# Four-direction selective-scan block with attention and FP8 feed-forward

A Trainium2 kernel in raw Bass, and a series of changes to it. Each change is traced through the code, then its result is given.

The kernel loops over eight images, and each of the five engines runs its own instruction stream with hand-placed semaphores. An image passes through five phases: loading and transposing tokens with normalisation statistics, a 3x3 convolution as nine shifted matmuls, a selective scan over four directions in eight chunks of 512 positions, gating with the output projection, and attention followed by an FP8 feed-forward. Phase buffers such as `xtok`, `qx` and `fin` are carved from one SBUF tensor, `arena`, and all matmul results pass through the eight PSUM banks of `ps`. Within a phase, counting semaphores order producers and consumers; between phases `rendezvous` drains every engine and counts `phase_done`.

## The inputs

The reference program's inputs, by name, type and shape:

~~~text
x: float32 [8, 64, 64, 96]
L0_conv_in_proj_w: float32 [384, 96]
L0_conv_conv_w: float32 [192, 1, 3, 3]
L0_conv_conv_b: float32 [192]
L0_conv_x_proj_weight: float32 [4, 38, 192]
L0_conv_dt_projs_weight: float32 [4, 192, 6]
L0_conv_dt_projs_bias: float32 [4, 192]
L0_conv_A_logs: float32 [768, 16]
L0_conv_Ds: float32 [768]
L0_conv_ln_w: float32 [192]
L0_conv_ln_b: float32 [192]
L0_conv_out_proj_w: float32 [96, 192]
L1_attn_Wqkv: float32 [96, 288]
L1_attn_bqkv: float32 [288]
L1_attn_Wff: float32 [96, 96]
L1_attn_bff: float32 [96]
L1_ffn_W1: float32 [384, 96]
L1_ffn_b1: float32 [384]
L1_ffn_W2: float32 [96, 384]
L1_ffn_b2: float32 [96]
~~~

## The kernel

This version passes the check below. Parts that the changes do not touch are left out, as marked.

~~~python
from contextlib import ExitStack
import concourse.bass as bass
import numpy as np
from concourse import mybir
F32 = mybir.dt.float32
F16 = mybir.dt.float16
F8 = mybir.dt.float8e5
ALU = mybir.AluOpType
ACT = mybir.ActivationFunctionType
AX_X = mybir.AxisListType.X
P = 128
B, H, W, D = 8, 64, 64, 96
L = H * W
DI, NS, RANK, K = 192, 16, 6, 4
DLO, DHI = 128, DI - 128
T = 512
NCH = L // T
GD = P // NS
NBLK = DI // 32
NSTEP = DI // GD // 2
NGRP = 2 * NSTEP
K_ORDER = (0, 2, 1, 3)
ROWS = T // W
TT = L // P
QT = T // P
WP = W + 2
FF = 4 * D
FM = FF // P
HEADS = 6
EPS_GN, EPS_LN = 1e-5, 1e-5
XCLAMP = 30.0
NPH = 5
N_LOADS = 27
N_PREP = 6 + 27
ENGINES = 5
def build(nc, io, out, nb=B):
    ctx = ExitStack()
    with ctx:
        def sb(name, shape, dt=F32):
            return ctx.enter_context(nc.sbuf_tensor(name, shape, dt))
        def sem(name):
            return ctx.enter_context(nc.semaphore(name))
# ... lines 43 to 68 left out
        w1q = sb("w1q", [D, FF], F8)
        w2q = sb("w2q", [P, FM, D], F8)
        b1q8 = sb("b1q8", [P, FM], F8)
        b1q = sb("b1q", [P, FM])
        b2q8 = sb("b2q8", [P, D], F8)
        b2q = sb("b2q", [P, D])
# ... lines 75 to 80 left out
        ARENA = 19200
        arena = sb("arena", [P, ARENA])
        ps = ctx.enter_context(nc.psum_tensor("ps", [P, 8, T], F32))
        def bank(i):
            return ps[:, i, :]
        class Carve:
            def __init__(self):
                self.at = 0
            def __call__(self, n, rows=P):
                v = arena[0:rows, self.at:self.at + n]
                self.at += n
                assert self.at <= ARENA, self.at
                return v
        w_loaded, w_prep, w_fold, w_foldc = sem("w_loaded"), sem("w_prep"), sem("w_fold"), sem("w_foldc")
        w_act, passed = sem("w_act"), sem("passed")
        phase_done = sem("phase_done")
        x_loaded, xpose, xt_copied, gn_stat, gn_mean = sem("x_loaded"), sem("xpose"), sem("xt_copied"), sem("gn_stat"), sem("gn_mean")
        gn_v, gn_std, gn_nb, gn_nb2 = sem("gn_v"), sem("gn_std"), sem("gn_nb"), sem("gn_nb2")
        conv_done, conv_silu, u_placed = sem("conv_done"), sem("conv_silu"), sem("u_placed")
        pre_filled, relu_done, e_done, sq_done, ln_done = sem("pre_filled"), sem("relu_done"), sem("e_done"), sem("sq_done"), sem("ln_done")
        t_done, m_done, delta_done, du_done, bc_copied = sem("t_done"), sem("m_done"), sem("delta_done"), sem("du_done"), sem("bc_copied")
        p_loaded = sem("p_loaded")
        bc_ready, decay_ready, drive_ready, scan_done = sem("bc_ready"), sem("decay_ready"), sem("drive_ready"), sem("scan_done")
        state_saved, weighted, summed, y_added = sem("state_saved"), sem("weighted"), sem("summed"), sem("y_added")
        d_dup, d_shift, d_y, d_mean, d_cen, d_sq, d_var = (sem("d_" + n) for n in ("dup", "shift", "y", "mean", "cen", "sq", "var"))
        d_std, d_rs, d_yn, d_aff, d_z, d_sz, d_g, d_out, d_x1 = (
            sem("d_" + n) for n in ("std", "rs", "yn", "aff", "z", "sz", "g", "out", "x1"))
        e_v, e_v1, e_sqr, e_sd, e_xa, e_sm, e_smc = (sem("e_" + n) for n in ("v", "v1", "sqr", "sd", "xa", "sm", "smc"))
        e_tp, e_tc, e_at, e_x2 = (sem("e_" + n) for n in ("tp", "tc", "at", "x2"))
        f_tp, f_qx, f_h, f_y16, f_h16, f_qh, f_o, f_o16, f_s16, f_fin, stored = (
            sem("f_" + n) for n in ("tp", "qx", "h", "y16", "h16", "qh", "o", "o16", "s16", "fin", "stored"))
        block = ctx.enter_context(nc.Block())
        def wait_apart(eng, s, value):
            eng.wait_ge(s, value)
            eng.sem_inc(passed, 1)
        def rendezvous(eng, b, ph):
            eng.drain().then_inc(phase_done, 1)
            wait_apart(eng, phase_done, b * (NPH * ENGINES) + (ph + 2) * ENGINES)
        xT_img = xT[:, :].rearrange("p (h w) -> p h w", w=WP)
        cv = Carve()
        xtok = cv(TT * D).rearrange("p (t d) -> p t d", d=D)
        gst = cv(NCH * 6, D).rearrange("p (c s) -> p c s", s=6)
        gmv = cv(2, D)
        gsm = cv(8, D)
        cvw = Carve()
        w_in = cvw(2 * DI, D)
        w_cw = cvw(9 * DI, D).rearrange("p (t d) -> p t d", d=DI)
        w_dx = cvw(K * DI, RANK).rearrange("p (k d) -> p k d", d=DI)
        w_dt = cvw(K * DI, RANK).rearrange("p (k d) -> p k d", d=DI)
        w_1 = cvw(FF, D)
        w_2 = cvw(FM * D).rearrange("p (m d) -> p m d", d=D)
        w_b1 = cvw(FM)
        w_b2 = cvw(D)
        DUPW = ROWS * 2 * W + 72
# ... lines 135 to 144 left out
        RDA, RH, RW = 3, 2, 4
# ... lines 146 to 173 left out
        qx = cv(T // 4, D).bitcast(F8)
        y16 = [cv(T // 2).bitcast(F16) for _ in range(FM)]
        h16 = [cv(T // 2).bitcast(F16) for _ in range(FM)]
        qh = [cv(T // 4).bitcast(F8) for _ in range(FM)]
        o16 = cv(QT * D // 2).bitcast(F16).rearrange("p (q d) -> p q d", d=D)
        s16 = cv(QT * D // 2).bitcast(F16).rearrange("p (q d) -> p q d", d=D)
        fin = cv(QT * D).rearrange("p (q d) -> p q d", d=D)
        x_dram = io["x"].rearrange("b (t p) d -> b p t d", p=P)
        out_dram = out.rearrange("b (c q p) d -> b p c q d", p=P, q=QT)
        def rotated(tile, rows, pitch, start):
            return tile[rows, bass.ds(start, ROWS * pitch)].rearrange("p (r s) -> p r s", s=pitch)[:, :, 0:W]
        def seq_rows(ap, r0):
            return ap.rearrange("p (w h) -> p h w", h=H)[:, bass.ds(r0, ROWS), :]
        STEPS = [(i, j) for i in range(4) for j in range(3)]
        SUMS = {}
# ... lines 189 to 191 left out
        def group(s, a):
            i, j = STEPS[s]
            return (2 * j + a) * 4 + i
        class Chunk:
            def __init__(self, b, kk, c, first=False):
                self.b, self.kk, self.c, self.first = b, kk, c, first
                self.k = K_ORDER[kk]
                self.rev, self.dir = self.k >= 2, self.k % 2
                self.r0 = DHI * self.dir
                self.t0 = ((NCH - 1 - c) if self.rev else c) * T
                self.par = None
                self.early = isinstance(c, int) and kk == 0 and c < 2
            def n(self, per, local):
                return self.b * (K * NCH * per) + (self.kk * NCH + self.c) * per + local
            def saved(self, local):
                return self.b * (K * (NCH - 1) * NSTEP) + self.kk * (NCH - 1) * NSTEP + local
        def chunks(eng, b, body, pre):
            def at(kk, c, par, first=False):
                ch = Chunk(b, kk, c, first)
                ch.par = par
                return ch
            pre(at(0, 0, 0, True))
            for kk in range(K):
                body(at(kk, 0, 0, kk == 0), at(kk, 1, 1), 0)
                with eng.Fori(0, (NCH - 2) // 2) as m:
                    body(at(kk, m * 2 + 1, 1), at(kk, m * 2 + 2, 0), 1)
                    body(at(kk, m * 2 + 2, 0), at(kk, m * 2 + 3, 1), 1)
                body(at(kk, NCH - 1, 1), at(kk + 1, 0, 0) if kk + 1 < K else None, 2)
        @block.sync
        def _(sp):
            loads = [(ident, "ident"), (gmat, "gmat"), (spread[:].rearrange("p i m -> p (i m)"), "spread"),
                     (gather[:].rearrange("p i m -> p (i m)"), "gather"), (hmask, "hmask"),
                     (w_in, "w_in"), (w_cw.rearrange("p t d -> p (t d)"), "cw"),
                     (w_dx.rearrange("p k d -> p (k d)"), "w_dx"), (w_dt.rearrange("p k d -> p (k d)"), "w_dt"),
                     (xw_lo[:, :, 2 * P:], "xbc_lo"), (xw_hi[:, :, 2 * P:], "xbc_hi"),
                     (dtb[:].rearrange("p a k -> p (a k)"), "dtb"), (negA[:].rearrange("p k g -> p (k g)"), "alog"),
                     (dsk[:].rearrange("p a k -> p (a k)"), "dsk"), (cb, "cb"), (lnw, "lnw"), (lnb, "lnb"),
                     (wo[:, 0, :], "wo_lo"), (wo[0:DHI, 1, :], "wo_hi"), (wqkv, "wqkv"), (wqt, "wqt"), (wff, "wff"),
                     (bff[D:D + 1, :], "bff"), (w_1, "w1t"), (w_2.rearrange("p m d -> p (m d)"), "w2t"),
                     (w_b1, "b1"), (w_b2, "b2")]
            assert len(loads) == N_LOADS
            for dst, name in loads:
                sp.dma_start(dst if isinstance(dst, bass.AP) else dst[:, :], io[name]).then_inc(w_loaded, 16)
            sp.sem_inc(stored, 16)
            sp.drain().then_inc(phase_done, 1)
            sp.wait_ge(phase_done, ENGINES)
            def load_x(sp, b):
                for c in range(NCH):
                    sp.dma_start(xtok[:, c * QT:(c + 1) * QT, :], x_dram[bass.ds(b, 1), :, c * QT:(c + 1) * QT, :].rearrange("o p t d -> p (o t) d"))\
                        .then_inc(x_loaded, 16)
            with sp.Fori(0, nb) as b:
                load_x(sp, b)
                wait_apart(sp, x_loaded, (b * 2 + 1) * (16 * NCH))
                rendezvous(sp, b, 0)
                rendezvous(sp, b, 1)
                def pre(ch):
                    if not ch.early:
                        wait_apart(sp, bc_ready, ch.n(NSTEP, -NSTEP))
                    q = packed[ch.par]
                    sp.wait_ge(delta_done, ch.n(2, 1))
                    sp.dma_start(q[0:64, 0, :], dl[0][0:64, :]).then_inc(p_loaded, 16)
                    sp.dma_start(q[0:64, 1, :], dl[0][64:128, :]).then_inc(p_loaded, 16)
                    sp.wait_ge(du_done, ch.n(2, 1))
                    sp.dma_start(q[64:128, 0, :], du[0][0:64, :]).then_inc(p_loaded, 16)
                    sp.dma_start(q[64:128, 1, :], du[0][64:128, :]).then_inc(p_loaded, 16)
                    sp.wait_ge(delta_done, ch.n(2, 2))
                    r = slice(ch.r0, ch.r0 + DHI)
                    sp.dma_start(q[0:64, 2, :], dl[1][r, :]).then_inc(p_loaded, 16)
                    sp.wait_ge(du_done, ch.n(2, 2))
                    sp.dma_start(q[64:128, 2, :], du[1][r, :]).then_inc(p_loaded, 16)
                chunks(sp, b, lambda ch, nx, kind: pre(nx) if nx else None, pre)
                rendezvous(sp, b, 2)
                load_x(sp, b)
                wait_apart(sp, x_loaded, (b * 2 + 2) * (16 * NCH))
                rendezvous(sp, b, 3)
                with sp.Fori(0, NCH) as c:
                    sp.wait_ge(f_fin, b * NCH + c + 1)
                    sp.dma_start(out_dram[bass.ds(b, 1), :, bass.ds(c, 1), :, :].rearrange("o p c q d -> p (o c q) d"), fin)\
                        .then_inc(stored, 16)
                wait_apart(sp, stored, b * (16 * NCH) + 16 * NCH + 16)
                rendezvous(sp, b, 4)
        @block.gpsimd
        def _(pool):
            pool.memset(xT[:, :], 0.0).then_inc(w_prep, 1)
            pool.memset(avg[:, :], 1.0 / DI).then_inc(w_prep, 1)
            pool.memset(c30[:, :], XCLAMP).then_inc(w_prep, 1)
            pool.memset(one[:, :], 1.0).then_inc(w_prep, 1)
            pool.memset(eps5[:, :], EPS_GN).then_inc(w_prep, 1)
            pool.memset(xw_hi[:, :, 0:2 * P], 0.0).then_inc(w_prep, 1)
            pool.wait_ge(w_loaded, 16 * N_LOADS)
            for t in range(9):
                pool.tensor_tensor(wconv[:, t, 0:DLO], w_in[:, 0:DLO], w_cw[:, t, 0:DLO], ALU.mult).then_inc(w_prep, 1)
                for z in range(2):
                    pool.tensor_tensor(wconv[:, t, DLO + z * DHI:DLO + (z + 1) * DHI], w_in[:, DLO:DI], w_cw[:, t, DLO:DI],
                                       ALU.mult).then_inc(w_prep, 1)
            pool.drain().then_inc(phase_done, 1)
            pool.wait_ge(phase_done, ENGINES)
            with pool.Fori(0, nb) as b:
                rendezvous(pool, b, 0)
                rendezvous(pool, b, 1)
                def softplus_part(ch, z):
                    pool.wait_ge(sq_done, ch.n(2, z + 1))
                    pool.tensor_tensor(t_q[:, :], t_e[:, :], t_q[:, :], ALU.subtract).then_inc(t_done, 1)
                def times_u(ch, z):
                    pool.wait_ge(delta_done, ch.n(2, z + 1))
                    if not ch.first:
                        pool.wait_ge(p_loaded, ch.n(96, 0))
                    uu = u_lo[:, ch.dir, bass.ds(ch.t0, T)] if z == 0 else u_hi[:, bass.ds(ch.t0, T)]
                    pool.tensor_tensor(du[z][:, :], dl[z][:, :], uu, ALU.mult).then_inc(du_done, 1)
                def pre(ch):
                    for z in range(2):
                        softplus_part(ch, z)
                        times_u(ch, z)
                def body(ch, nx, kind):
                    for s in range(NSTEP):
                        pool.wait_ge(scan_done, ch.n(NGRP, 2 * s + 2))
                        if s == 0:
                            pool.wait_ge(bc_copied, ch.n(2, 2))
                        if not (ch.first and s < RW):
                            pool.wait_ge(summed, ch.n(NSTEP, s - RW + 1))
                        pool.tensor_tensor(wgt[s % RW], hst[s % RH], c_rep[ch.par].unsqueeze(1).to_broadcast([P, 2, T]),
                                           ALU.mult).then_inc(weighted, 1)
                        if nx:
                            if s in (3, 7):
                                softplus_part(nx, s // 4)
                            if s in (5, 9):
                                times_u(nx, s // 6)
                chunks(pool, b, body, pre)
                rendezvous(pool, b, 2)
                with pool.Fori(0, NCH) as r:
                    n = b * NCH + r
                    pool.wait_ge(d_aff, n * 2 + 2)
                    pool.wait_ge(d_sz, n * 2 + 2)
                    pool.tensor_tensor(yv[0], sqv[0], zv[0], ALU.mult).then_inc(d_g, 1)
                    pool.tensor_tensor(yv[1], sqv[1], zv[1], ALU.mult).then_inc(d_g, 1)
                rendezvous(pool, b, 3)
                rendezvous(pool, b, 4)
        @block.scalar
        def _(act):
            act.wait_ge(w_loaded, 16 * N_LOADS)
            act.activation(negA[:], negA[:], ACT.Exp).then_inc(w_act, 1)
            act.wait_ge(w_act, 1)
            act.activation(negA[:], negA[:], ACT.Copy, scale=-1.0).then_inc(w_act, 1)
            act.activation(wz[:, :], w_in[:, DI:2 * DI], ACT.Copy).then_inc(w_act, 1)
            act.activation(nb30[:], dtb[:], ACT.Copy, scale=-1.0, bias=XCLAMP).then_inc(w_act, 1)
            act.sem_inc(conv_silu, 8)
            act.drain().then_inc(phase_done, 1)
            act.wait_ge(phase_done, ENGINES)
            with act.Fori(0, nb) as b:
                for c in range(NCH):
# ... lines 342 to 362 left out
                def clamp_exp(ch, z):
                    act.wait_ge(pre_filled, ch.n(4, z + 1))
                    if not (ch.first and z == 0):
                        act.wait_ge(delta_done, ch.n(2, z))
                    act.activation(t_e[:, :], bank(7)[:, :], ACT.Relu, scale=-1.0, bias=nb30[:, z, ch.k:ch.k + 1]).then_inc(relu_done, 1)
                    act.wait_ge(relu_done, ch.n(2, z + 1))
                    act.activation(t_e[:, :], t_e[:, :], ACT.Exp, scale=-1.0, bias=c30[:, :]).then_inc(e_done, 1)
                def square_log(ch, z):
                    act.wait_ge(e_done, ch.n(2, z + 1))
                    act.activation(t_q[:, :], t_e[:, :], ACT.Square, scale=0.5 ** 0.5).then_inc(sq_done, 1)
                    act.activation(t_l[:, :], t_e[:, :], ACT.Ln, bias=one[:, :]).then_inc(ln_done, 1)
                def copy_bc(ch, z):
                    act.wait_ge(pre_filled, ch.n(4, 3 + z))
                    if not ch.early:
                        if z == 0:
                            act.wait_ge(drive_ready, ch.n(NGRP, -NGRP))
                        else:
                            act.wait_ge(weighted, ch.n(NSTEP, -NSTEP))
                    act.activation((b_rep, c_rep)[z][ch.par], bank(7), ACT.Copy).then_inc(bc_copied, 1)
                def pre(ch):
                    for z in range(2):
                        clamp_exp(ch, z)
                        square_log(ch, z)
                    copy_bc(ch, 0)
                    copy_bc(ch, 1)
                def save_state(ch, s):
                    act.wait_ge(scan_done, ch.n(NGRP, 2 * s + 2))
                    col = 0 if ch.rev else T - 1
                    act.activation(state[:, 2 * s:2 * s + 2], hst[s % RH][:, :, col], ACT.Copy).then_inc(state_saved, 1)
                prev = {}
                def body(ch, nx, kind):
                    for s in range(NSTEP):
                        act.wait_ge(bc_ready, ch.n(NSTEP, s + 1))
                        if not (ch.first and s < RDA):
                            act.wait_ge(scan_done, ch.n(NGRP, 2 * (s - RDA) + 2))
# ... lines 398 to 402 left out
                        if s == 0:
                            if kind != 0:
                                p = Chunk(ch.b, ch.kk, ch.c - 1)
                                save_state(p, NSTEP - 1)
                        elif kind != 2:
                            save_state(ch, s - 1)
# ... lines 409 to 440 left out
                for ln in range(2):
# ... lines 442 to 449 left out
                                continue
                            act.wait_ge(e_sm, b * 5 + i + 1)
                            act.activation(dst, bank(bk)[0:rows, 0:cols], ACT.Copy).then_inc(e_smc, 1)
                        with act.Fori(0, NCH) as c:
                            act.wait_ge(e_tp, b * NCH + c + 1)
                            act.activation(xaT, bank(5)[0:D + 1, :], ACT.Copy).then_inc(e_tc, 1)
                    else:
                        with act.Fori(0, NCH) as c:
                            n = b * NCH + c
                            wait_apart(act, f_tp, n + 1)
                            act.activation(qx, bank(0)[0:D, :], ACT.Copy, saturate=False).then_inc(f_qx, 1)
                            for m in range(FM):
                                act.wait_ge(f_h, n * FM + m + 1)
                                act.activation(y16[m], bank(1 + m), ACT.Copy).then_inc(f_y16, 1)
                            for m in range(FM):
                                act.wait_ge(f_y16, n * FM + m + 1)
                                act.activation(h16[m], y16[m], ACT.Relu, bias=b1q[:, m:m + 1]).then_inc(f_h16, 1)
                            act.wait_ge(f_o, n + 1)
                            act.activation(o16, bank(4)[:, 0:QT * D].rearrange("p (q d) -> p q d", d=D), ACT.Copy).then_inc(f_o16, 1)
                rendezvous(act, b, 4)
        @block.tensor
        def _(pe):
            pe.wait_ge(w_loaded, 16 * N_LOADS)
            for k in range(K):
                r0 = DHI * (k % 2)
                if k >= 2:
                    pe.wait_ge(w_foldc, 4 * (k - 1))
                pe.matmul(bank(2 * (k % 2))[:, 0:DI], w_dx[:, k, 0:DLO], w_dt[:, k, :], start=True, stop=True).then_inc(w_fold, 1)
                pe.matmul(bank(2 * (k % 2) + 1)[r0:r0 + DHI, 0:DI], w_dx[:, k, DLO:DI], w_dt[:, k, :], start=True, stop=True).then_inc(w_fold, 1)
            pe.drain().then_inc(phase_done, 1)
            pe.wait_ge(phase_done, ENGINES)
            pe.wait_ge(w_prep, N_PREP)
            with pe.Fori(0, nb) as b:
                pe.wait_ge(x_loaded, (b * 2 + 1) * (16 * NCH))
                for c in range(NCH):
                    if c >= 2:
                        pe.wait_ge(xt_copied, b * (NCH + 1) + c - 1)
                    for q in range(QT):
                        mm = pe.transpose(bank(c % 2)[0:D, q * P:(q + 1) * P], xtok[:, c * QT + q, :], ident[:, :])
                    mm.then_inc(xpose, 1)
                pe.wait_ge(gn_v, b * 5 + 2)
                pe.matmul(bank(2)[0:D, 0:2], gmat[:, :], gmv, start=True, stop=True).then_inc(gn_mean, 1)
                rendezvous(pe, b, 0)
                with pe.Fori(0, NCH // 2) as r2:
                    for par in range(2):
                        n = b * NCH + r2 * 2 + par
                        pe.wait_ge(conv_silu, n * 4 + 4)
                        for z in range(2):
                            for t in range(9):
                                dy, dx = t // 3, t % 3
                                mm = pe.matmul(bank(2 * par + z).rearrange("p (r w) -> p r w", w=W), wconv[:, t, z * P:(z + 1) * P],
                                               xT_img[:, bass.ds(r2 * (2 * ROWS) + (par * ROWS + dy), ROWS), dx:dx + W],
                                               start=(t == 0), stop=(t == 8))
                        mm.then_inc(conv_done, 1)
                rendezvous(pe, b, 1)
                def project(ch, z):
                    if z == 0 and not ch.first:
                        pe.wait_ge(bc_copied, ch.n(2, 0))
                    if z in (1, 2):
                        pe.wait_ge(m_done, ch.n(2, z))
                    if z == 3:
                        pe.wait_ge(bc_copied, ch.n(2, 1))
                    pe.matmul(bank(7), xw_lo[:, ch.k, z * P:(z + 1) * P], u_lo[:, ch.dir, bass.ds(ch.t0, T)], start=True, stop=False)
                    pe.matmul(bank(7), xw_hi[:, ch.k, z * P:(z + 1) * P], u_hi[:, bass.ds(ch.t0, T)], start=False, stop=True)\
                        .then_inc(pre_filled, 1)
                def pre(ch):
                    for z in range(4):
                        project(ch, z)
                def sum_states(ch, steps):
                    pe.wait_ge(weighted, ch.n(NSTEP, steps[-1] + 1))
                    for s in steps:
                        i, j = STEPS[s]
                        if i == 0 and j == 0 and not ch.first:
                            pe.wait_ge(y_added, ch.n(2, 0))
                        for a in range(2):
                            blk = 2 * j + a
                            row = 32 * blk if blk < 4 else ch.r0 + 32 * (blk - 4)
                            mm = pe.matmul(bank(5 if blk < 4 else 6)[row:row + 32, :], gather[:, i, :], wgt[s % RW][:, a, :],
                                           start=(i == 0), stop=(i == 3))
                        mm.then_inc(summed, 1)
                def body(ch, nx, kind):
                    if not ch.first:
                        kk, c = (ch.kk, ch.c - 1) if kind else (ch.kk - 1, NCH - 1)
                        before = Chunk(ch.b, kk, c, kk == 0 and isinstance(c, int) and c == 0)
                    pe.wait_ge(p_loaded, ch.n(96, 96))
                    for s in range(NSTEP):
                        i, j = STEPS[s]
                        if not (ch.first and s == 0):
# ... lines 538 to 540 left out
                        for n, (row, bk) in enumerate(((0, 3), (32, 4), (64, (2 * s) % 3), (96, (2 * s + 1) % 3))):
                            mm = pe.matmul(bank(bk), spread[row:row + 32, i, :], q[row:row + 32, j, :], start=True, stop=True)
                        mm.then_inc(bc_ready, 1)
                        for steps in SUMS.get(s, []):
                            sum_states(ch, steps)
                        if not ch.first:
                            for steps in SUMS.get(s + NSTEP, []):
                                sum_states(before, steps)
                        if nx and s in (1, 5, 9, 11):
                            project(nx, {1: 0, 5: 1, 9: 2, 11: 3}[s])
                    if nx is None:
                        for s in range(NSTEP, 2 * NSTEP):
                            for steps in SUMS.get(s, []):
                                sum_states(ch, steps)
                chunks(pe, b, body, pre)
                rendezvous(pe, b, 2)
                with pe.Fori(0, NCH) as r:
                    n = b * NCH + r
                    rhs = xT_img[:, bass.ds(r * ROWS + 1, ROWS), 1:W + 1]
                    pe.matmul(bank(2).rearrange("p (r w) -> p r w", w=W), wz[:, 0:DLO], rhs, start=True, stop=True).then_inc(d_z, 1)
                    pe.matmul(bank(3)[0:DHI, :].rearrange("p (r w) -> p r w", w=W), wz[:, DLO:DI], rhs, start=True, stop=True).then_inc(d_z, 1)
# ... lines 562 to 567 left out
                    pe.wait_ge(d_g, n * 2 + 2)
                    for q in range(QT):
                        pe.matmul(bank(4)[:, q * D:(q + 1) * D], yv[0][:, q * P:(q + 1) * P], wo[:, 0, :], start=True, stop=False)
                        mm = pe.matmul(bank(4)[:, q * D:(q + 1) * D], yv[1][:, q * P:(q + 1) * P], wo[0:DHI, 1, :], start=False, stop=True)
# ... lines 572 to 586 left out
                for c in range(NCH):
                    n = b * NCH + c
                    if c:
                        pe.wait_ge(e_tc, n)
                    for q in range(QT):
                        mm = pe.transpose(bank(5)[0:D + 1, q * P:(q + 1) * P], xa[:, c * QT + q, :], ident[:, :])
                    mm.then_inc(e_tp, 1)
                    if c == 0:
# ... lines 595 to 597 left out
                    pe.wait_ge(e_tc, n + 1)
                    for q in range(QT):
                        mm = pe.matmul(bank(6)[:, q * D:(q + 1) * D], xaT[:, q * P:(q + 1) * P], m_sb, start=True, stop=True)
                    mm.then_inc(e_at, 1)
                pe.wait_ge(e_xa, b * 3 + 3)
                for c in range(NCH):
                    n = b * NCH + c
                    for q in range(QT):
                        mm = pe.transpose(bank(0)[0:D, q * P:(q + 1) * P], xa[:, c * QT + q, 0:D], ident[:, :])
                    mm.then_inc(f_tp, 1)
                    wait_apart(pe, f_qx, n + 1)
                    for m in range(FM):
                        pe.matmul(bank(1 + m), w1q[:, m * P:(m + 1) * P], qx, start=True, stop=True).then_inc(f_h, 1)
                    if c:
                        pe.wait_ge(f_o16, n)
                    wait_apart(pe, f_qh, n * FM + FM)
                    for q in range(QT):
                        for m in range(FM):
                            mm = pe.matmul(bank(4)[:, q * D:(q + 1) * D], qh[m][:, q * P:(q + 1) * P], w2q[:, m, :],
                                           start=(m == 0), stop=(m == FM - 1))
                    mm.then_inc(f_o, 1)
                rendezvous(pe, b, 4)
        @block.vector
        def _(dve):
            dve.wait_ge(w_loaded, 16 * N_LOADS)
            dve.wait_ge(w_prep, 6)
            for k in range(K):
# ... lines 625 to 636 left out
            dve.tensor_copy(b1q[:, :], b1q8[:, :]).then_inc(w_foldc, 1)
            dve.tensor_copy(b2q[:, :], b2q8[:, :]).then_inc(w_foldc, 1)
            dve.sem_inc(u_placed, 8)
            dve.drain().then_inc(phase_done, 1)
            dve.wait_ge(phase_done, ENGINES)
            with dve.Fori(0, nb) as b:
                for c in range(NCH):
                    dve.wait_ge(xt_copied, b * (NCH + 1) + c + 1)
                    dve.bn_stats(gst[:, c, :], xT_img[:, ROWS * c + 1:ROWS * (c + 1) + 1, 1:W + 1]).then_inc(gn_stat, 1)
                wait_apart(dve, gn_stat, b * NCH + NCH)
                dve.bn_aggr(gmv, gst.rearrange("p c s -> p (c s)")).then_inc(gn_v, 1)
                dve.wait_ge(gn_v, b * 5 + 1)
                dve.scalar_tensor_tensor(gmv[:, 1:2], gmv[:, 0:1], gmv[:, 0:1], gmv[:, 1:2], ALU.mult, ALU.add).then_inc(gn_v, 1)
                dve.wait_ge(gn_mean, b + 1)
                dve.tensor_copy(gsm[:, 0:2], bank(2)[0:D, 0:2]).then_inc(gn_v, 1)
                dve.wait_ge(gn_v, b * 5 + 3)
                dve.scalar_tensor_tensor(gsm[:, 5:6], gsm[:, 0:1], gsm[:, 0:1], gsm[:, 1:2], ALU.mult, ALU.subtract).then_inc(gn_v, 1)
                dve.wait_ge(gn_v, b * 5 + 4)
                dve.tensor_scalar(gsm[:, 6:7], gsm[:, 5:6], -1.0, EPS_GN, ALU.mult, ALU.add).then_inc(gn_nb2, 1)
# ... lines 656 to 675 left out
                def at_least_log(ch, z):
                    dve.wait_ge(ln_done, ch.n(2, z + 1))
                    dve.scalar_tensor_tensor(t_l[:, :], bank(7)[:, :], dtb[:, z, ch.k:ch.k + 1], t_l[:, :], ALU.add, ALU.max)\
                        .then_inc(m_done, 1)
                def make_delta(ch, z):
                    dve.wait_ge(m_done, ch.n(2, z + 1))
                    dve.wait_ge(t_done, ch.n(2, z + 1))
                    if not ch.first:
                        dve.wait_ge(p_loaded, ch.n(96, 0))
                        dve.wait_ge(du_done, ch.n(2, 0))
                    dve.tensor_tensor(dl[z][:, :], t_q[:, :], t_l[:, :], ALU.max).then_inc(delta_done, 1)
                def pre(ch):
                    for z in range(2):
                        at_least_log(ch, z)
                        make_delta(ch, z)
                def add_y(ch):
                    cols = bass.ds(ch.t0, T)
                    r = slice(ch.r0, ch.r0 + DHI)
                    for z, (y, rows, bk, uu) in enumerate((((y_d[:, :], y_a)[ch.dir], slice(0, P), 5, u_lo[:, 0, :]),
                                                           (y_hi[:, :], r, 6, u_hi[:, :]))):
                        wait_apart(dve, summed, ch.n(NSTEP, NSTEP - 1 + z))
                        dst, src = y[rows, cols], bank(bk)[rows, :]
                        if ch.kk == 0:
                            i = dve.scalar_tensor_tensor(dst, uu[rows, cols], dsum[rows, z:z + 1], src, ALU.mult, ALU.add)
                        elif ch.kk == 2:
                            i = dve.tensor_copy(dst, src)
                        else:
                            i = dve.tensor_tensor(dst, src, dst, ALU.add)
                        i.then_inc(y_added, 1)
                def body(ch, nx, kind):
                    flip = slice(None, None, -1) if ch.rev else slice(None)
                    for s in range(NSTEP):
                        dve.wait_ge(bc_ready, ch.n(NSTEP, s + 1))
                        if s == 0:
                            dve.wait_ge(bc_copied, ch.n(2, 1))
                        for a in range(2):
# ... lines 712 to 714 left out
                            if a == 0:
                                if not (ch.first and s < RH):
                                    dve.wait_ge(weighted, ch.n(NSTEP, s - RH + 1))
                                if kind == 0:
                                    if s >= RH:
                                        dve.wait_ge(state_saved, ch.saved(s - 1))
                                elif kind == 1:
                                    dve.wait_ge(state_saved, ch.saved(ch.c * NSTEP + (s - 1)))
                                else:
                                    dve.wait_ge(state_saved, ch.saved(min(ch.c * NSTEP + s - 1, (NCH - 1) * NSTEP)))
                            dve.wait_ge(decay_ready, ch.n(NGRP, q + 1))
                            dve.wait_ge(drive_ready, ch.n(NGRP, q + 1))
# ... lines 727 to 731 left out
                        if nx:
                            if s in (3, 7):
                                at_least_log(nx, s // 4)
                            if s in (4, 8):
                                make_delta(nx, s // 8)
                    if nx is None:
                        add_y(ch)
                chunks(dve, b, body, pre)
                rendezvous(dve, b, 2)
                wait_apart(dve, x_loaded, (b * 2 + 2) * (16 * NCH))
                with dve.Fori(0, NCH) as r:
                    n = b * NCH + r
                    dve.wait_ge(d_dup, n * 6 + 6)
                    r3 = lambda v: v.rearrange("p (r w) -> p r w", w=W)
                    dve.tensor_tensor(r3(yv[0]), rotated(dup_d, slice(0, P), 2 * W - 1, W - r * ROWS),
                                      rotated(dup_a, slice(0, P), 2 * W + 1, r * ROWS), ALU.add).then_inc(d_y, 1)
                    dve.wait_ge(d_shift, n + 1)
                    dve.tensor_tensor(r3(yv[1]), rotated(dup_h, slice(0, DHI), 2 * W - 1, W - r * ROWS), r3(y_sh), ALU.add).then_inc(d_y, 1)
                    dve.wait_ge(d_mean, n + 1)
# ... lines 751 to 757 left out
                    dve.wait_ge(d_out, n + 1)
                    dve.tensor_tensor(x1[:, bass.ds(r * QT, QT), :], bank(4)[:, 0:QT * D].rearrange("p (q d) -> p q d", d=D),
                                      xtok[:, bass.ds(r * QT, QT), :], ALU.add).then_inc(d_x1, 1)
                rendezvous(dve, b, 3)
                wide = lambda v: v.unsqueeze(2).to_broadcast([P, TT, D])
                for ln in range(2):
# ... lines 764 to 777 left out
                    if ln == 0:
# ... lines 779 to 783 left out
                        with dve.Fori(0, NCH) as c:
                            n = b * NCH + c
                            dve.wait_ge(e_at, n + 1)
                            xc = x1[:, bass.ds(c * QT, QT), :]
                            dve.tensor_tensor(xc, bank(6)[:, 0:QT * D].rearrange("p (q d) -> p q d", d=D), xc, ALU.add).then_inc(e_x2, 1)
                        dve.wait_ge(e_x2, b * NCH + NCH)
                    else:
                        with dve.Fori(0, NCH) as c:
                            n = b * NCH + c
                            for m in range(FM):
                                wait_apart(dve, f_h16, n * FM + m + 1)
                                dve.tensor_copy(qh[m], h16[m], saturate=False).then_inc(f_qh, 1)
                            dve.wait_ge(f_o16, n + 1)
                            dve.tensor_tensor(s16, o16, b2q[:, :].unsqueeze(1).to_broadcast([P, QT, D]), ALU.add).then_inc(f_s16, 1)
                            dve.wait_ge(f_s16, n + 1)
                            dve.wait_ge(stored, n * 16 + 16)
                            dve.tensor_tensor(fin, s16, x1[:, bass.ds(c * QT, QT), :], ALU.add).then_inc(f_fin, 1)
                rendezvous(dve, b, 4)
def layouts(a):
    f = np.float32
    win, cw = a["L0_conv_in_proj_w"], a["L0_conv_conv_w"]
    xp, dt = a["L0_conv_x_proj_weight"], a["L0_conv_dt_projs_weight"]
    def lo_hi(v):
        return np.stack([v[:DLO], np.concatenate([v[DLO:], v[DLO:]])], axis=1)
    bc = np.stack([np.concatenate([np.tile(xp[k, RANK:RANK + NS], (GD, 1)), np.tile(xp[k, RANK + NS:], (GD, 1))]).T
# ... lines 809 to 823 left out
    return {
# ... lines 825 to 829 left out
        "w_in": win.T, "cw": np.tile(cw.reshape(DI, 9).T.reshape(1, -1), (D, 1)),
# ... lines 831 to 837 left out
        "wqkv": wqkv, "wqt": wqkv[:, :D].T, "wff": a["L1_attn_Wff"], "bff": a["L1_attn_bff"][None],
        "w1t": a["L1_ffn_W1"].T, "w2t": a["L1_ffn_W2"].T.reshape(FM, P, D).transpose(1, 0, 2).reshape(P, -1),
        "b1": a["L1_ffn_b1"].reshape(FM, P).T, "b2": np.tile(a["L1_ffn_b2"][None], (P, 1)),
    }
def kernel(**inputs):
# ... lines 843 to 846 left out
    for name, a in layouts({n: np.asarray(v) for n, v in inputs.items()}).items():
        a = np.ascontiguousarray(a)
        arrays["in_" + name] = a
        io[name] = nc.dram_tensor("in_" + name, a.shape, mybir.dt.from_np(a.dtype), kind="ExternalInput").ap()
    out = nc.dram_tensor("out_tokens", (B, L, D), F32, kind="ExternalOutput").ap()
# ... lines 852 to 855 left out
~~~

## The check

Each version is built for the chip and then run in the instruction-level simulator with its race detector on. The run must end, and the outputs must be finite and agree with the reference within bounds. A version can fail by a data race (a PSUM bank conflict among them), a semaphore race, a deadlock, NaN or inf, wrong values, a read of memory that it has not written, or a refusal by the build. The simulator fills memory that was never written with NaN and refuses most reads of bytes that still belong to an earlier tile.

## Change 1, to the kernel above

~~~diff
--- before.py
+++ after.py
@@ -480,7 +480,7 @@
             pe.wait_ge(phase_done, ENGINES)
             pe.wait_ge(w_prep, N_PREP)
             with pe.Fori(0, nb) as b:
-                pe.wait_ge(x_loaded, (b * 2 + 1) * (16 * NCH))
+                pe.wait_ge(x_loaded, b * 16 + 16)
                 for c in range(NCH):
                     if c >= 2:
                         pe.wait_ge(xt_copied, b * (NCH + 1) + c - 1)
~~~

The tensor engine's wait on `x_loaded` before the transposes now uses `b * 16 + 16`, while `load_x` is left as it was. Two things are to be checked: whether that count means every `xtok` chunk read by `pe.transpose` has landed, and whether for later `b` the count cannot be met by loads of an earlier image.

`NCH` is 4096 // 512 = 8, and `load_x` issues eight DMAs into `xtok`, each with `.then_inc(x_loaded, 16)`. One call therefore adds 128. The transposes that follow the changed wait read `xtok[:, c * QT + q, :]` for c from 0 to 7, which is all eight pieces. For b = 0 the wait now asks for 16, one eighth of that total.

All eight DMAs are in flight on one semaphore. The Trainium skill, "DMA: Bandwidth & Descriptors", states that completion is not in issue order and that increments of concurrent DMAs mix in a shared count. The value 16 can thus be supplied by the first load, by a later one, or by parts of several. The wait names no particular piece as landed, and at least seven of the eight are not covered. This is a semaphore race on `x_loaded`.

A second fault lies in later images. Image 0 adds 256 through two `load_x` calls, so the value 32 for b = 1 is already met. The b = 0 wait comes first and is where the version fails.

Verdict: it fails with a semaphore race.

Result: the version failed with a semaphore race.

~~~text
SemaphoreRace: PE (I-5581) waits for semaphore $107 x_loaded >= 16, which can be met by SP (I-91) (incremented it to 16) and also by SP (I-121) (incremented it to 112): on hardware the wait may pass after either.
~~~

## Change 2, to the kernel above

~~~diff
--- before.py
+++ after.py
@@ -605,12 +605,12 @@
                     for q in range(QT):
                         mm = pe.transpose(bank(0)[0:D, q * P:(q + 1) * P], xa[:, c * QT + q, 0:D], ident[:, :])
                     mm.then_inc(f_tp, 1)
-                    wait_apart(pe, f_qx, n + 1)
+                    pe.wait_ge(f_qx, n + 1)
                     for m in range(FM):
                         pe.matmul(bank(1 + m), w1q[:, m * P:(m + 1) * P], qx, start=True, stop=True).then_inc(f_h, 1)
+                    pe.wait_ge(f_qh, n * FM + FM)
                     if c:
                         pe.wait_ge(f_o16, n)
-                    wait_apart(pe, f_qh, n * FM + FM)
                     for q in range(QT):
                         for m in range(FM):
                             mm = pe.matmul(bank(4)[:, q * D:(q + 1) * D], qh[m][:, q * P:(q + 1) * P], w2q[:, m, :],
@@ -643,7 +643,7 @@
                 for c in range(NCH):
                     dve.wait_ge(xt_copied, b * (NCH + 1) + c + 1)
                     dve.bn_stats(gst[:, c, :], xT_img[:, ROWS * c + 1:ROWS * (c + 1) + 1, 1:W + 1]).then_inc(gn_stat, 1)
-                wait_apart(dve, gn_stat, b * NCH + NCH)
+                dve.wait_ge(gn_stat, b * NCH + NCH)
                 dve.bn_aggr(gmv, gst.rearrange("p c s -> p (c s)")).then_inc(gn_v, 1)
                 dve.wait_ge(gn_v, b * 5 + 1)
                 dve.scalar_tensor_tensor(gmv[:, 1:2], gmv[:, 0:1], gmv[:, 0:1], gmv[:, 1:2], ALU.mult, ALU.add).then_inc(gn_v, 1)
~~~

The waits on `f_qx`, `f_qh` and `gn_stat` become plain `wait_ge` calls, and the `f_qh` wait moves ahead of the `f_o16` wait. Two things are to be checked: whether `qh` is complete and `bank(4)` has been read out before its next matmuls in the new order, and whether `bn_aggr` starts only after all `bn_stats` writes to `gst`.

`FM` is 384 // 128 = 3. For chunk n the vector engine adds one to `f_qh` per `qh[m]`, and `n * FM + FM` is the full total through that chunk. The scalar engine adds one to `f_o16` after copying `bank(4)` into `o16`, and n counts cover chunks 0 to n - 1. For c above 0 both waits still stand before the first matmul into `bank(4)`, so that matmul has both guarantees in either order. At c = 0 there is no `f_o16` wait before or after the change.

The new order makes no circle: the tensor engine issues no matmul between the two waits, so it needs the same two counts as before. `f_qh` for chunk n needs `f_h`, whose matmuls are already issued above it. The copy into `o16` for chunk n - 1 waits for `f_o` at n, which the tensor engine signalled in its previous trip. `qx` is still guarded by `f_qx` at n + 1, one increment per chunk.

For `gst`, the loop over c issues eight `bn_stats`, each with `.then_inc(gn_stat, 1)`. An image adds 8, and `b * NCH + NCH` equals 8(b + 1), reached only when all eight have completed. `dve.bn_aggr` stands behind that wait in the vector stream, so every column group of `gst` is written.

Verdict: it passes the check.

Result: the version passed the check.

## Change 3, to the kernel above

~~~diff
--- before.py
+++ after.py
@@ -268,7 +268,7 @@
                     sp.wait_ge(f_fin, b * NCH + c + 1)
                     sp.dma_start(out_dram[bass.ds(b, 1), :, bass.ds(c, 1), :, :].rearrange("o p c q d -> p (o c q) d"), fin)\
                         .then_inc(stored, 16)
-                wait_apart(sp, stored, b * (16 * NCH) + 16 * NCH + 16)
+                sp.wait_ge(stored, b * (16 * NCH) + 16 * NCH + 16)
                 rendezvous(sp, b, 4)
         @block.gpsimd
         def _(pool):
@@ -456,7 +456,7 @@
                     else:
                         with act.Fori(0, NCH) as c:
                             n = b * NCH + c
-                            wait_apart(act, f_tp, n + 1)
+                            act.wait_ge(f_tp, n + 1)
                             act.activation(qx, bank(0)[0:D, :], ACT.Copy, saturate=False).then_inc(f_qx, 1)
                             for m in range(FM):
                                 act.wait_ge(f_h, n * FM + m + 1)
~~~

The sync engine's wait on `stored` and the scalar engine's wait on `f_tp` become plain `wait_ge` calls without the increment of `passed`. Two things are to be checked: whether `f_tp` at `n + 1` orders the write of `qx` after the previous chunk's matmuls that read it, and whether the `stored` count covers every output DMA from `fin` before the last `rendezvous`.

The tensor engine's trip for chunk n - 1 issues three matmuls that read `qx`, then the `bank(4)` matmuls, and only afterwards chunk n's transposes, the last of which carries `mm.then_inc(f_tp, 1)`. One increment per chunk makes n + 1 the count of chunk n. The Trainium skill, "TensorE: Matmul & The Clock Gate", states that matmuls complete in program order and that a transpose is a matmul. The count therefore proves that the old `qx` readers are finished and that `bank(0)` holds chunk n. The activation that writes `qx` stands behind this wait in the scalar stream.

`stored` starts with `sp.sem_inc(stored, 16)`, and each image adds eight DMAs of 16, which is 128. The wait asks for 128b + 128 + 16, exactly the sum of all increments through image b. It opens only when every DMA has given its full 16, so all reads of `fin` are over. The sync engine reaches `rendezvous(sp, b, 4)` after that, and the next image's `load_x` follows it. Both values are the same without the increment behind them, and no printed line waits on `passed`.

Verdict: it passes the check.

Result: the version passed the check.
